# A change to a kernel

A Trainium2 kernel in raw Bass. Each change is traced through the code before it is run; then its result is given, and at the end why.

## The inputs

From the reference program:

~~~python
kernel_name = 'mk_metaformer_d2_conv_nhwc256_r4_8f92ba'
~~~

The reference program's inputs, by name, type and shape:

~~~text
x: float32 [4, 16, 16, 64]
L0_conv_Wq: float32 [64, 64]
L0_conv_Wk: float32 [64, 64]
L0_conv_Wv: float32 [64, 64]
L0_conv_w_lr: float32 [64]
L0_conv_w_forget: float32 [64]
L0_conv_w_eta: float32 [64]
L0_conv_w1_0: float32 [64, 128]
L0_conv_w2_0: float32 [128, 64]
L0_conv_w1_1: float32 [64, 128]
L0_conv_w2_1: float32 [128, 64]
L0_ffn_Wr: float32 [64, 8]
L0_ffn_br: float32 [8]
L0_ffn_ln_g: float32 [8, 64]
L0_ffn_ln_b: float32 [8, 64]
L0_ffn_W1: float32 [8, 64, 256]
L0_ffn_b1: float32 [8, 256]
L0_ffn_W2: float32 [8, 256, 64]
L0_ffn_b2: float32 [8, 64]
L1_conv_w1: float32 [1, 1, 64, 16]
L1_conv_b1: float32 [1, 1, 1, 16]
L1_conv_w2: float32 [3, 3, 64, 16]
L1_conv_b2: float32 [1, 1, 1, 16]
L1_conv_w3: float32 [1, 1, 64, 1]
L1_conv_b3: float32 [1, 1, 1, 1]
L1_ffn_U_i: float32 [64, 64]
L1_ffn_V_i: float32 [64, 64]
L1_ffn_b_i: float32 [64]
L1_ffn_U_f: float32 [64, 64]
L1_ffn_V_f: float32 [64, 64]
L1_ffn_b_f: float32 [64]
L1_ffn_U_c: float32 [64, 64]
L1_ffn_V_c: float32 [64, 64]
L1_ffn_b_c: float32 [64]
L1_ffn_U_o: float32 [64, 64]
L1_ffn_V_o: float32 [64, 64]
L1_ffn_b_o: float32 [64]
~~~

## The kernel

This version passes the check below. Parts that the changes do not touch are left out, as marked.

~~~python
from contextlib import ExitStack
import concourse.bass as bass
from concourse import mybir
import numpy as np
F32 = mybir.dt.float32
ALU = mybir.AluOpType
ACT = mybir.ActivationFunctionType
AX = mybir.AxisListType.X
B, T, C, D = 4, 16, 16, 64
DE = 128
NTOK = B * T * C
NT = NTOK // 128
E, H, HC = 8, 256, 2
W = 16
S = W * W
PADW = W + 2
KAPPA = 0.044715
RT2PI = float(np.sqrt(2.0 / np.pi))
CH = 16
FILL, FILL_N = 3, 512
# ... lines 21 to 29 stand in the diff
PAIRS = (0, 2, 1, 3)
KROW = tuple((LO, HI)[k] for k in KIND)
HROW = tuple((HI, LO)[k] for k in KIND)
COL20 = tuple((slice(DE, DE + D), slice(DE + D, 2 * DE))[k] for k in KIND)
COL21 = tuple((slice(DE + D, 2 * DE), slice(DE, DE + D))[k] for k in KIND)
def wide(ap, n):
    return bass.AP(ap.tensor, ap.offset, [*ap.ap, [0, n]])
def mid(ap, n):
    return bass.AP(ap.tensor, ap.offset, [ap.ap[0], [0, n], *ap.ap[1:]])
def mid2(ap, n):
    return bass.AP(ap.tensor, ap.offset, [*ap.ap[:-1], [0, n], ap.ap[-1]])
def build(nc, i_, out):
    with ExitStack() as ctx:
        def sb(name, shape):
            return ctx.enter_context(nc.sbuf_tensor(name, shape, F32))
        names = {}
        def sem(name):
            if name not in names:
                names[name] = ctx.enter_context(nc.semaphore(name))
# ... lines 49 to 55 stand in the diff
        wr = sb("wr", [128, E])
        br = sb("br", [128, E])
        lng = sb("lng", [128, E])
# ... lines 59 to 84 left out
        xnT = sb("xnT", [128, NTOK])
        th = sb("th", [128, NT, 3])
        logit = sb("logit", [128, NT, 3])
        thx = sb("thx", [128, NT, 3, 8])
        ones = sb("ones", [128, 128])
# ... lines 90 to 93 left out
        QV = sb("QV", [128, NT, 2 * D])
        kk = sb("kk", [128, T, B, 32])
        hT = sb("hT", [128, E, HC, NTOK // 2])
        kf, vn, gram = (hT[:, n, :, :].rearrange("p a c -> p (a c)") for n in range(3))
        kf, vn = (v.rearrange("p (t b c) -> p t b c", t=T, b=B) for v in (kf, vn))
        gram = gram.rearrange("p (t d) -> p t d", t=T)
        qq = sb("qq", [128, NTOK])
# ... lines 101 to 103 left out
        WB = B * 2 * DE
        P = part(0, B, 2 * DE)
        E_ = part(WB, B, 2 * DE)
        Bn = part(2 * WB, B, 2 * DE)
        Pf = part(3 * WB, B, 2 * DE)
        Q = part(4 * WB, B, 2 * DE)
        w2T = sb("w2T", [128, B, DE])
        w1T = sb("w1T", [128, B, D])
        g0T, r0T, g1T, da1T, h1z, dz, dh1z = (sb(n, [128, B, 32]) for n in ("g0T", "r0T", "g1T", "da1T", "h1z", "dz", "dh1z"))
# ... lines 113 to 119 stand in the diff
        a_one = sb("a_one", [1, 2])
        FZ = sb("FZ", [128, 2 * DE])
        FS = sb("FS", [128, 2, DE])
        FW1 = sb("FW1", [128, 2 * DE])
# ... lines 124 to 130 stand in the diff
        XT = KK
        x2A = sb("x2A", [128, NTOK])
        t1T = sb("t1T", [128, NTOK])
# ... lines 134 to 148 left out
        halves = QV[:, :, :].rearrange("p n c -> p (n c)")
# ... lines 150 to 176 left out
        def _(sp):
            sp.dma_start(xs[:, :, :], i_["x"]).then_inc(sem("ld_x"), 16)
            for dst, key, s in ((ident[:, :], "ident", "ld_id"), (wqkv[:, :], "wqkv", "ld_a"),
                                (gmask[:, :, :], "gmask", "ld_g"), (goff[:, :], "goff", "ld_g"), (memw[:, :, :], "memw", "ld_m"),
# ... lines 181 to 192 left out
        def _(pool):
            nc.gpsimd.memset(warm[:, :], 0.0).then_inc(sem("warm"), 1)
            nc.gpsimd.memset(idle[:, :], 0.0)
            nc.gpsimd.memset(xnT[:, :], 0.0).then_inc(sem("idle"), 1)
# ... lines 197 to 202 stand in the diff
            nc.gpsimd.memset(gx[:, :, :, 0], 0.0)
            nc.gpsimd.memset(gx[:, :, :, 1], 1.0)
            nc.gpsimd.memset(gx[:, 0, :, 3], 1.0)
            nc.gpsimd.memset(gx[:, 1, :, 3], 0.0).then_inc(sem("gx_init"), 1)
            for t in (*img, *zim):
                nc.gpsimd.memset(t[:, :, :], 0.0)
            nc.gpsimd.memset(qq[:, :], 0.0).then_inc(sem("cleared"), 1)
# ... lines 210 to 232 stand in the diff
            nc.gpsimd.tensor_tensor(w1g[:, :, :], w1[:, :, :], wide(lng[:, :], 128), ALU.mult).then_inc(sem("w1g"), 1)
            pool.wait_ge(sem("f_y"), 2)
            nc.gpsimd.memset(W3, 0.0).then_inc(sem("zeros3"), 1)
            nc.gpsimd.memset(hist[:, :, :], 0.0).then_inc(sem("h_zeros"), 1)
        @block.tensor
        def _(pe):
            def busy(count, bank):
                for _ in range(count):
                    nc.tensor.matmul(bk[:, bank, 0:512], idle[:, 0:128], idle[:, 128:128 + 512], start=True, stop=True)
            def gap(place, bank, first):
                for _ in range(GAP[place]):
                    nc.tensor.matmul(bk[:, bank, first:512], idle[:, 0:128], idle[:, 128:128 + 512 - first], start=True, stop=True)
            pe.wait_ge(sem("idle"), 1)
            busy(AFTER[2], 7)
            pe.wait_ge(sem("ld_id"), 16)
            pe.wait_ge(sem("ln"), 1)
            for n in range(NT):
                ins = nc.tensor.transpose(bk[0:D, n // 4, (n % 4) * 128:(n % 4 + 1) * 128], xn[:, n, :], ident[:, :])
                if n % 4 == 3:
                    ins.then_inc(sem("xnT_ps"), 1)
            busy(AFTER[4], 7)
            pe.wait_ge(sem("ld_a"), 16)
            for n in range(NT):
# ... lines 256 to 270 stand in the diff
            pe.wait_ge(sem("kk_v"), 1)
            def a0_products(w, k, first):
                for b in PAIRS:
                    c = (b % 2) * C
                    for e in (LO, HI):
                        ins = nc.tensor.matmul(bk[e, KIND[b], c:c + C], w[KROW[b], b, e], k[KROW[b], b, 0:C],
# ... lines 277 to 293 stand in the diff
                    ins = nc.tensor.matmul(bk[32 * b:32 * b + C, 6 + t // 8, c:c + C], kk[LO, t, b, 0:C], kk[LO, t + 1, b, 0:C],
                                           start=True, stop=True, skip_group_check=True)
            ins.then_inc(sem("gram_ps"), 1)
            pe.wait_ge(sem("gates"), 1)
            busy(1, 2)
            pe.wait_ge(sem("masks"), 1)
            def pair(k):
                return slice(2 * k * C, (2 * k + 2) * C)
            for t in range(T):
                n = t + 1
                for k, r in enumerate((HI, LO)):
                    nc.tensor.matmul(bk[r, 2, pair(k)], ident[r, r], kk[r, t, 2 * k:2 * k + 2, 0:C], start=True, stop=False, skip_group_check=True)
# ... lines 306 to 309 left out
                for b in PAIRS:
                    ins = nc.tensor.matmul(bk[HROW[b], 2, b * C:(b + 1) * C], P[:, b, COL20[b]], g0T[:, b, 0:C], start=False, stop=True,
                                           skip_group_check=True)
# ... lines 313 to 319 stand in the diff
                pe.wait_ge(sem("y0"), n)
                gap(1, 0, 128)
                if t:
                    pe.wait_ge(sem("p1_new"), t)
                pe.wait_ge(sem("h1z"), n)
                for b in PAIRS:
                    c = 32 + (b % 2) * C
# ... lines 327 to 340 stand in the diff
                                           skip_group_check=True)
                ins.then_inc(sem("pred_ps"), 1)
                pe.wait_ge(sem("w2T"), n)
                for b in range(B):
                    ins = nc.tensor.transpose(bk[:, 3, b * DE:(b + 1) * DE], P[:, b, 0:DE], ident[:, :])
                ins.then_inc(sem("w1T_ps"), 1)
                pe.wait_ge(sem("dz"), n)
                for b in PAIRS:
                    c = 64 + (b % 2) * C
# ... lines 350 to 356 stand in the diff
                    ins = nc.tensor.transpose(bk[:, 6, 256 + k * DE:256 + (k + 1) * DE],
                                              tile[:, :, :].rearrange("p b c -> p (b c)"), ident[:, :])
                ins.then_inc(sem("toks_ps"), 1)
                pe.wait_ge(sem("da1T"), n)
                pe.wait_ge(sem("w1T"), n)
                for b in PAIRS:
                    ins = nc.tensor.matmul(bk[KROW[b], 2, 64 + b * C:64 + (b + 1) * C], w1T[:, b, :], da1T[:, b, 0:C],
# ... lines 364 to 371 stand in the diff
                for b in range(B):
                    nc.tensor.matmul(bk[32 * b:32 * b + C, 2, 128:128 + DE], dh1z[:, b, 0:C], w2T[:, b, :], start=True, stop=True)
                nc.tensor.transpose(bk[:, 2, 256:256 + DE], dh1z[:, :, :].rearrange("p b c -> p (b c)"), ident[:, :]).then_inc(sem("dg0_ps"), 1)
                pe.wait_ge(sem("toks"), n)
                if t:
                    pe.wait_ge(sem("E_new"), B * t)
# ... lines 378 to 389 stand in the diff
                    nc.tensor.matmul(bk[HROW[b], 4 + b, 0:DE], h1tok[r, HROW[b]], da1tok[r, :], start=True, stop=True)
                pe.wait_ge(sem("da0tok"), n)
                for b in range(B):
                    r = slice(32 * b, 32 * b + C)
                    nc.tensor.matmul(bk[KROW[b], 4 + b, 0:DE], ktok[r, :], da0tok[r, :], start=True, stop=True)
                pe.wait_ge(sem("dh1tok"), n)
                for b in range(B):
                    r = slice(32 * b, 32 * b + C)
# ... lines 398 to 403 stand in the diff
                                                   stop=True, skip_group_check=True)
                    ins.then_inc(sem("a0T"), 1)
            pe.wait_ge(sem("FZ"), 1)
            nc.tensor.matmul(bk[:, 0, 0:2 * DE], dup[:, :], FZ[:, :], start=True, stop=True).then_inc(sem("FW1_ps"), 1)
            busy(AFTER[0], 1)
            pe.wait_ge(sem("FW1"), 1)
            for n in range(2):
                nc.tensor.matmul(bk[:, 2 + n, :], FW1[:, 0:DE], qq[:, n * 512:(n + 1) * 512], start=True,
# ... lines 412 to 422 left out
            for n in range(NT):
# ... lines 424 to 427 left out
                ins = nc.tensor.matmul(bk[:, n // 4, (n % 4) * D:(n % 4 + 1) * D], h1F[:, n * 128:(n + 1) * 128], ident[:, 64:128],
# ... lines 429 to 434 left out
            for c in range(HC):
                nc.tensor.matmul(bk[:, 4 + c, 0:E], ident[:, :], b1[:, c, :], start=True, stop=False, skip_group_check=True)
            for e in range(E):
                for c in range(HC):
                    r = slice(c * D, (c + 1) * D)
                    ins = nc.tensor.matmul(bk[:, 4 + c, e:e + 1], w1[r, e, :], lnb[r, e:e + 1], start=False, stop=True,
                                           skip_group_check=True)
# ... lines 442 to 447 left out
            busy(AFTER[1], 7)
            pe.wait_ge(sem("XT"), 1)
            for n in range(NT):
                ins = nc.tensor.transpose(bk[:, 2 + n // 4, (n % 4) * 128:(n % 4 + 1) * 128], XT[:, n, :], ident[:, :])
# ... lines 452 to 460 left out
            def up_proj(g):
                if g % E == 0:
                    pe.wait_ge(sem("x2A"), 2 * (g // E + 1))
                for c in range(HC):
                    k = g * HC + c
                    r = slice(c * D, (c + 1) * D)
# ... lines 467 to 475 left out
            def down_proj(g):
                hf, e = g // E, g % E
                if e == 0:
                    nc.tensor.matmul(bk[0:D, 2 + hf, :], b2[:, :], W8T[:, hf * 512:(hf + 1) * 512], start=True, stop=False,
                                     skip_group_check=True)
                pe.wait_ge(sem("hw"), g + 1)
                for c in range(HC):
                    ins = nc.tensor.matmul(bk[c * D:(c + 1) * D, 2 + hf, :], w2[:, e, c, :], hT[:, e, c, :],
                                           start=(e == 0 and c == 1), stop=(e == E - 1), skip_group_check=True)
# ... lines 485 to 527 left out
            def taps(bank, kind, src, first, last):
                for k in range(9):
                    ins = nc.tensor.matmul(bk[:, bank, 0:S], cw[:, kind, k, :], src[:, k // 3:k // 3 + W, k % 3:k % 3 + W],
                                           start=(first and k == 0), stop=(last and k == 8), skip_group_check=True)
                return ins
            busy(AFTER[6], 0)
# ... lines 534 to 544 left out
            for g in range(2):
                pe.wait_ge(sem("rz"), g + 1)
                for c in range(2):
                    ins = nc.tensor.transpose(bk[:, 2 + g, c * 128:(c + 1) * 128], rz[g][:, c * 128:(c + 1) * 128], ident[:, :])
                ins.then_inc(sem("A3_ps"), 1)
            busy(AFTER[7], 0)
            pe.wait_ge(sem("ln"), 3)
            for c in range(2):
                for b in range(B):
                    ins = nc.tensor.transpose(bk[0:D, 4 + b // 2, (b % 2 * 2 + c) * 128:(b % 2 * 2 + c + 1) * 128], xn[:, 2 * b + c, :], ident[:, :])
            ins.then_inc(sem("t3T_ps"), 1)
            busy(AFTER[8], 7)
# ... lines 557 to 560 left out
            HALF = (slice(0, D), slice(D, 2 * D))
            def inputs_part(chunk, g):
                nc.tensor.matmul(bk[:, 3 * (chunk % 2) + g, 0:CH * B], lu[:, g, :], t3T[:, chunk * CH:(chunk + 1) * CH, :],
                                 start=True, stop=False, skip_group_check=True)
            def recurrent(s, g, k, n):
                c = s % CH * B
                return nc.tensor.matmul(bk[HALF[n], 3 * (s // CH % 2) + g, c:c + B], lvh[HALF[k], g, :], hist[HALF[k], s, :],
                                        start=False, stop=True, skip_group_check=True)
# ... lines 569 to 591 left out
            for n in range(NT):
                b, c = n // 2, n % 2
                ins = nc.tensor.transpose(bk[:, 7, n * D:(n + 1) * D], hist[0:D, 1 + c * 128:1 + (c + 1) * 128, b], ident[0:D, 0:D])
            ins.then_inc(sem("hs_ps"), 1)
        @block.scalar
        def _(act):
# ... lines 598 to 605 left out
            for n in range(2):
                act.wait_ge(sem("xnT_ps"), n + 1)
                nc.scalar.copy(xnT[0:D, n * 512:(n + 1) * 512], bk[0:D, n, :]).then_inc(sem("xnT"), 1)
            qkv = bk[:, 4:8, :].rearrange("p k (n c) -> p (k n) c", n=2)
# ... lines 610 to 623 stand in the diff
            b3 = bk[:, 3, D:]
            w1T_ps = bass.AP(b3.tensor, b3.offset, [b3.ap[0], [3 * D, 2], [DE, 2], [1, D]])
            def carried(t, bs):
                for b in bs:
                    nc.scalar.activation(Bn[:, b, :], E_[:, b, :], ACT.Copy, scale=gates[:, 0, b, t + 1:t + 2]).then_inc(sem("Bn"), 1)
            for t in range(T):
                n = t + 1
                a0 = bk[:, 0:2, 0:32].rearrange("p k (b c) -> p k b c", b=2)
                a1 = bk[:, 0:2, 32:64].rearrange("p k (b c) -> p k b c", b=2)
                def pairs(tile):
                    return tile[:, :, 0:C].rearrange("p (k b) c -> p k b c", k=2)
                if t == 0:
                    act.wait_ge(sem("pads"), 1)
# ... lines 637 to 648 stand in the diff
                nc.scalar.copy(h1z[:, :, 0:C], bk[:, 2, 0:B * C].rearrange("p (b c) -> p b c", b=B)).then_inc(sem("h1z"), 1)
                act.wait_ge(sem("t0"), n)
                nc.scalar.activation(s0[:, :, :], t0[:, :, :], ACT.Square).then_inc(sem("s0"), 1)
                act.wait_ge(sem("w2T_ps"), n)
                nc.scalar.mul(w2T[:, :, :].rearrange("p b e -> p (b e)"), bk[:, 3, :], 0.5).then_inc(sem("w2T"), 1)
                act.wait_ge(sem("a1T"), n)
                nc.scalar.activation(pairs(g1T), a1, ACT.Gelu_apprx_tanh).then_inc(sem("g1T"), 1)
# ... lines 656 to 663 stand in the diff
                    act.wait_ge(sem("E_new"), B * t - 2)
                    carried(t, (3, 2))
                act.wait_ge(sem("toks_ps"), n)
                nc.scalar.copy(toks[:, :, :], bk[:, 6:8, 256:512]).then_inc(sem("toks"), 1)
                act.wait_ge(sem("late_ps"), n)
                nc.scalar.copy(late[:, :], bk[:, 3, 192:512]).then_inc(sem("late"), 1)
                if 0 < t < T - 1:
                    act.wait_ge(sem("E_new"), B * t)
# ... lines 672 to 681 left out
            for k, dst in enumerate((c1a, c1b, c1a)):
                act.wait_ge(sem("c1_ps"), k + 1)
                nc.scalar.copy(dst[:, :], bk[0:D + 1, 2 + k % 2, 0:D + 1]).then_inc(sem("c1"), 1)
                if k == 0:
                    act.wait_ge(sem("b1e_ps"), 1)
                    nc.scalar.copy(b1e[:, :, :], bk[:, 4:6, 0:E]).then_inc(sem("b1e"), 1)
# ... lines 688 to 690 left out
            for n in range(2):
                act.wait_ge(sem("XT_ps"), n + 1)
                for c in range(2):
                    nc.scalar.copy(x2A[c * D:(c + 1) * D, n * 512:(n + 1) * 512], bk[0:D, 2 + n, :]).then_inc(sem("x2A"), 1)
# ... lines 695 to 707 left out
            for n in range(2):
                nc.scalar.copy(W8T[:, n * 512:(n + 1) * 512], bk[0:E, n, :]).then_inc(sem("W8T"), 1)
# ... lines 710 to 713 left out
            act.wait_ge(sem("ones"), 1)
            for n in range(2):
                act.wait_ge(sem("xcT_ps"), n + 1)
                nc.scalar.copy(xcT[0:D, n * 512:(n + 1) * 512], bk[0:D, 4 + n, :]).then_inc(sem("xcT"), 1)
# ... lines 718 to 728 left out
            for c in range(2):
                nc.scalar.copy(
# ... lines 731 to 733 left out
            for s in range(S):
                cols = slice(s % CH * B, (s % CH + 1) * B)
# ... lines 736 to 743 left out
        def _(dve):
            links, norms = [0], [0]
            def link(ins):
                links[0] += 1
                ins.then_inc(sem("dve"), 1)
                dve.wait_ge(sem("dve"), links[0])
            def newton(y, v, tmp):
                link(nc.vector.tensor_tensor(tmp, y, y, ALU.mult))
                link(nc.vector.scalar_tensor_tensor(tmp, tmp, -0.5, v, ALU.mult, ALU.mult))
                link(nc.vector.scalar_tensor_tensor(y, tmp, 1.5, y, ALU.add, ALU.mult))
            def rstd():
                norms[0] += 1
                dve.wait_ge(sem("std"), norms[0])
                link(nc.vector.reciprocal(sd[:, :], sd[:, :]))
                newton(sd[:, :], rs[:, :], nt[:, 0:NT])
            def norm(src, dst, eps, signal):
                for n in range(NT):
                    ins = nc.vector.bn_stats(bst[:, n, :], src[:, n, :])
                link(ins)
                for n in range(NT):
                    ins = nc.vector.bn_aggr(mv[:, n, :], bst[:, n, :])
                link(ins)
                nc.vector.tensor_scalar(rs[:, :], mv[:, :, 1], eps, None, ALU.add).then_inc(sem("var"), 1)
                nc.vector.tensor_tensor(xc[:, :, :], src, wide(mv[:, :, 0], D), ALU.subtract)
                rstd()
                ins = nc.vector.tensor_tensor(dst, xc[:, :, :], wide(sd[:, :], D), ALU.mult)
# ... lines 770 to 775 left out
            for k in range(2):
                nc.vector.tensor_copy(P[:, 2 * k:2 * k + 2, 0:DE], mid(memw[:, k, 0:DE], 2)).then_inc(sem("p_in"), 1)
                nc.vector.tensor_copy(P[:, 2 * k:2 * k + 2, DE:2 * DE], mid(memw[:, k, DE:2 * DE], 2)).then_inc(sem("p_in"), 1)
# ... lines 779 to 786 stand in the diff
            for k in range(2):
                dve.wait_ge(sem("qksq"), k + 1)
                ins = nc.vector.tensor_reduce(qkr[:, 4 * k:4 * k + 4, :], qksq[:, 4 * k:4 * k + 4, :].rearrange("p n (a c) -> p n a c", a=2),
                                              AX, ALU.add)
            link(ins)
            nc.vector.tensor_scalar(qkv2[:, :, :], qkr[:, :, :], 1e-24, None, ALU.max).then_inc(sem("qk_sq"), 1)
            dve.wait_ge(sem("qk_n"), 1)
            link(nc.vector.reciprocal(qkr[:, :, :], qkr[:, :, :]))
            newton(qkr[:, :, :], qkv2[:, :, :], nt[:, :].rearrange("p (n a) -> p n a", a=2))
            qkv = bk[:, 4:8, :].rearrange("p k (n c) -> p (k n) c", n=2)
            for k in range(2):
                r = slice(4 * k, 4 * k + 4)
                ins = nc.vector.tensor_tensor(KK[:, r, :].rearrange("p n (a c) -> p n a c", a=2), mid2(qkv[:, r, D:2 * D], 2),
                                              wide(wide(qkr[:, r, 1], 2), D), ALU.mult)
                ins.then_inc(sem("KK"), 1)
# ... lines 802 to 832 stand in the diff
                                               ALU.add).then_inc(sem("E_new"), 1)
            for t in range(T):
                n = t + 1
                a0 = bk[:, 0:2, 0:32].rearrange("p k (b c) -> p k b c", b=2)
                a1 = bk[:, 0:2, 32:64].rearrange("p k (b c) -> p k b c", b=2)
                dg1 = bk[:, 0:2, 64:96].rearrange("p k (b c) -> p k b c", b=2)
                dve.wait_ge(sem("q0"), n)
                nc.vector.scalar_tensor_tensor(four(u0), four(q0), 1.0 / KAPPA, a0, ALU.add, ALU.mult).then_inc(sem("u0"), 1)
                nc.vector.scalar_tensor_tensor(four(y0), four(q0), 1.0 / (3 * KAPPA), a0, ALU.add, ALU.mult).then_inc(sem("y0"), 1)
                if t:
                    first_weights(t)
                    if t > 1:
                        dve.wait_ge(sem("Bn"), B * (t - 1))
                    for b in (3, 2):
                        momentum(t, b)
                else:
                    dve.wait_ge(sem("gram_ps"), 1)
                    for k in range(2):
# ... lines 851 to 882 stand in the diff
            nc.vector.tensor_tensor(FS[:, 0, :], P[:, 0, C2], P[:, 1, C2], ALU.add)
            link(nc.vector.tensor_tensor(FS[:, 1, :], P[:, 2, C2], P[:, 3, C2], ALU.add))
            dve.wait_ge(sem("p1_new"), T)
            for k in range(2):
                nc.vector.tensor_tensor(FZ[KROW[2 * k], C1], P[KROW[2 * k], 2 * k, C1], P[KROW[2 * k], 2 * k + 1, C1], ALU.add)
                ins = nc.vector.tensor_tensor(FZ[HROW[2 * k], C2], P[HROW[2 * k], 2 * k, C1], P[HROW[2 * k], 2 * k + 1, C1], ALU.add)
            ins.then_inc(sem("FZ"), 1)
            nc.vector.tensor_tensor(FW2[:, 0:D], FS[:, 0, 0:D], FS[:, 1, D:2 * D], ALU.add)
            link(nc.vector.tensor_tensor(FW2[:, D:2 * D], FS[:, 0, D:2 * D], FS[:, 1, 0:D], ALU.add))
            nc.vector.tensor_scalar(FW2[:, :], FW2[:, :], 1.0 / B, None, ALU.mult).then_inc(sem("FW2"), 1)
            dve.wait_ge(sem("ld_3"), 48)
            nc.vector.tensor_scalar(sc0[:, :, 1:D], mid(w3[:, 0:D - 1], NT), 1.0, None, ALU.add)
            for n in range(2):
                dve.wait_ge(sem("f_h1_ps"), n + 1)
                nc.vector.tensor_tensor(h1F[64:128, n * 512:(n + 1) * 512], bk[64:128, 4 + n, :], qq[KROW[2 * n], n * 512:(n + 1) * 512],
                                        ALU.add).then_inc(sem("f_h1"), 1)
            for n in range(2):
# ... lines 900 to 902 left out
                link(ins)
            link(norm(xs[:, :, :], XT[:, :, D:2 * D], 1e-5, None))
            link(nc.vector.tensor_tensor(st[:, :], sd[:, :], sd[:, :], ALU.mult))
            link(nc.vector.tensor_tensor(rs[:, :], mv[:, :, 1], st[:, :], ALU.mult))
            nc.vector.tensor_scalar(rs[:, :], rs[:, :], 1e-5, None, ALU.add).then_inc(sem("var"), 1)
            rstd()
            nc.vector.tensor_tensor(XT[:, :, 0:D], XT[:, :, D:2 * D], wide(sd[:, :], D), ALU.mult).then_inc(sem("XT"), 1)
# ... lines 910 to 913 left out
            link(nc.vector.tensor_tensor(L[:, :, :], bk[:, 0, 0:NT * E].rearrange("p (n e) -> p n e", n=NT), mid(br[:, :], NT), ALU.add))
            def first_max(src, m, pick):
                link(nc.vector.tensor_reduce(m[:, :], src[:, :, :], AX, ALU.max))
                link(nc.vector.tensor_tensor(eq[:, :, :], src[:, :, :], wide(m[:, :], E), ALU.is_equal))
                flat = "p n e -> p (n e)"
                link(nc.vector.tensor_tensor_scan(cum[:, :, :].rearrange(flat), notfirst[:, :], eq[:, :, :].rearrange(flat),
                                                  0.0, ALU.mult, ALU.add))
                link(nc.vector.scalar_tensor_tensor(pick[:, :, :], cum[:, :, :], 1.0, eq[:, :, :], ALU.is_equal, ALU.mult))
            first_max(L, m1, pick1)
            link(nc.vector.scalar_tensor_tensor(L2[:, :, :], pick1[:, :, :], -3.0e38, L[:, :, :], ALU.mult, ALU.add))
# ... lines 924 to 927 left out
            link(nc.vector.tensor_scalar(p1[:, :], p1[:, :], 0.5, 0.5, ALU.mult, ALU.add))
            link(nc.vector.tensor_tensor(pick1[:, :, :], pick1[:, :, :], wide(p1[:, :], E), ALU.mult))
            link(nc.vector.tensor_tensor(pick2[:, :, :], pick2[:, :, :], wide(p2[:, :], E), ALU.mult))
            nc.vector.tensor_tensor(W8[:, :, :], pick1[:, :, :], pick2[:, :, :], ALU.add).then_inc(sem("W8"), 1)
            link(nc.vector.tensor_tensor(pick3[:, :], ident[:, 0:E], ident[:, 32:32 + E], ALU.add))
            link(nc.vector.tensor_tensor(pick3[:, :], pick3[:, :], ident[:, 64:64 + E], ALU.add))
            nc.vector.tensor_copy(sel.rearrange("p (e m) -> p e m", e=E), wide(pick3[:, :], 128)).then_inc(sem("sel"), 1)
# ... lines 935 to 942 left out
            def split(n):
                cols = slice(n * 512, (n + 1) * 512)
                dve.wait_ge(sem("W8T"), n + 1)
                link(nc.vector.tensor_copy(W3[0:E, cols], W8T[:, cols]))
                link(nc.vector.tensor_tensor(rest[32:32 + E, cols], W8T[:, cols], W3[0:E, cols], ALU.subtract))
                link(nc.vector.tensor_copy(W3[32:32 + E, cols], rest[32:32 + E, cols]))
# ... lines 949 to 951 left out
            def add_back(hf):
                dve.wait_ge(sem("back"), hf + 1)
                link(nc.vector.tensor_tensor(xs[:, 4 * hf:4 * hf + 4, :], xs[:, 4 * hf:4 * hf + 4, :],
                                             bk[:, 2 + hf, 0:4 * D].rearrange("p (n d) -> p n d", n=4), ALU.add))
            for g in range(2 * E):
                dve.wait_ge(sem("hT"), (g + 1) * HC)
                dve.wait_ge(sem("spread"), g + 1)
                nc.vector.tensor_tensor(hT[:, g % E, :, :], hT[:, g % E, :, :], mid(bk[:, g % 2, :], HC), ALU.mult).then_inc(sem("hw"), 1)
# ... lines 960 to 971 left out
            for k, (need, bank) in enumerate(((1, 0), (2, 0), (3, 1))):
# ... lines 973 to 975 left out
            for g in range(2):
# ... lines 977 to 980 left out
                link(ins)
            link(nc.vector.tensor_tensor(prod[:, :, 1:D + 1], A3[:, :, :], mid(w3[:, :], NT), ALU.mult))
            link(nc.vector.tensor_reduce(st[:, :], prod[:, :, 1:D + 1], AX, ALU.add))
            link(nc.vector.tensor_scalar(prod[:, :, 0:1], wide(st[:, :], 1), -1.0, b3n[:, 0:1], ALU.mult, ALU.add))
            link(nc.vector.tensor_tensor_scan(scanned[:, :, :].rearrange("p n d -> p (n d)"), sc0[:, :, :].rearrange("p n d -> p (n d)"),
                                              prod[:, :, :].rearrange("p n d -> p (n d)"), 0.0, ALU.mult, ALU.subtract))
            link(nc.vector.tensor_tensor(xs[:, :, :], xs[:, :, :], scanned[:, :, 0:D], ALU.add))
# ... lines 988 to 1012 left out
def layouts(a):
    f = np.float32
    x = np.asarray(a["x"], f)
    o = {"x": np.ascontiguousarray(x.reshape(NT, 128, D).transpose(1, 0, 2))}
# ... lines 1017 to 1023 stand in the diff
    o["goff"] = np.repeat(off[None, :], 128, axis=0)
    w10, w11, w20, w21 = (np.asarray(a["L0_conv_" + k]) for k in ("w1_0", "w1_1", "w2_0", "w2_1"))
    kinds = [np.concatenate([np.concatenate(rows, axis=0), *cols], axis=1)
             for rows, cols in (((w10, w11), (w20, w21)), ((w11, w10), (w21, w20)))]
    o["memw"] = np.stack(kinds, axis=1)
    o["wr"] = np.asarray(a["L0_ffn_Wr"])
    o["br"] = np.repeat(np.asarray(a["L0_ffn_br"])[None, :], 128, axis=0)
    o["lng"] = np.tile(np.asarray(a["L0_ffn_ln_g"]).T, (2, 1))
    o["lnb"] = np.tile(np.asarray(a["L0_ffn_ln_b"]).T, (2, 1))
    o["w1"] = np.asarray(a["L0_ffn_W1"]).reshape(E, D, HC, 128).transpose(2, 1, 0, 3).reshape(128, E, 128)
    o["b1"] = np.asarray(a["L0_ffn_b1"]).reshape(E, HC, 128).transpose(2, 1, 0)
    o["w2"] = np.asarray(a["L0_ffn_W2"]).reshape(E, HC, 128, D).transpose(2, 0, 1, 3)
    o["b2"] = np.asarray(a["L0_ffn_b2"])
    nf = np.ones((128, NT, E), f)
    nf[:, :, 0] = 0.0
    o["notfirst"] = nf.reshape(128, NT * E)
    w1, b1 = np.asarray(a["L1_conv_w1"])[0, 0], np.asarray(a["L1_conv_b1"])[0, 0, 0]
    ps = np.zeros((4, D + 1, D + 1), f)
    for g in range(4):
        ps[g] = np.eye(D + 1, dtype=f)
        ps[g][:, 16 * g:16 * g + 16] = np.concatenate([w1, b1[None, :]], axis=0)
    o["c1p"] = ps.transpose(2, 0, 1)
    o["c1last"] = ps[3]
    w2 = np.asarray(a["L1_conv_w2"]).reshape(9, D, 16).transpose(1, 0, 2)
    cw = np.zeros((6, B, 32, 9, B, 2, 16), f)
# ... lines 1049 to 1061 left out
    o["cb2"] = np.tile(np.asarray(a["L1_conv_b2"]).reshape(16), 8)[:, None]
    o["w3"] = np.repeat(np.asarray(a["L1_conv_w3"]).reshape(1, D), 128, axis=0)
    o["b3"] = np.repeat(np.asarray(a["L1_conv_b3"]).reshape(1, 1), 128, axis=0)
    lu = np.stack([np.concatenate([a["L1_ffn_U_" + g], np.asarray(a["L1_ffn_b_" + g])[None]], axis=0) for g in "cio"], axis=1)
    o["lu"] = np.tile(lu, (1, 1, 2))
    o["lv"] = np.tile(np.stack([np.asarray(a["L1_ffn_V_" + g]) for g in "cio"], axis=1), (2, 1, 1))
    return {k: np.ascontiguousarray(v) for k, v in o.items()}
def kernel(**inputs):
# ... lines 1070 to 1080 left out
    return np.ascontiguousarray(got.transpose(1, 0, 2)).reshape(B, T, C, D)
~~~

## The check

Each version is built for the chip and then run in the instruction-level simulator with its race detector on. The run must end, and the outputs must be finite and agree with the reference within bounds. A version can fail by a data race, a semaphore race, a deadlock, NaN or inf, wrong values, a read of memory that it has not written, or a refusal by the build. The simulator fills memory that was never written with NaN and refuses most reads of bytes that still belong to an earlier tile. The race detector takes semaphore waits and drains, with what follows from them, as order. Queue order serves between TensorE's matmuls and transposes, except in the row-tile case below; on another engine it does not order a compute instruction's write after an earlier compute instruction's read, whatever the distance. It also counts as data races, when nothing orders them, two engines on one PSUM bank and 32-partition quadrant, reads included; two matmuls from different row tiles of one tiling mode into one bank and quadrant; and two Pool instructions in which different Q7 cores both read or both write the same 16 partitions, the cores being counted from each operand's start partition. A wait on an engine's compute instruction covers its earlier compute instructions. Most reads of SBUF or PSUM bytes last written under another tensor's name are refused, padding included.

## Change 1, to the kernel above

~~~diff
--- before.py
+++ after.py
@@ -21,9 +21,9 @@
 FILL_LAST = 256
 INPUT_STEPS = (2, 6, 10)
 LEAD = 6
-AFTER = (8, 14, 12, 14, 2, 20, 4, 39, 6)
-GAP = (3, 2)
-QKV = 3 * D + 3
+AFTER = (8, 14, 12, 11, 2, 20, 4, 39, 6)
+GAP = (1, 1)
+QKV = 2 * D + 3
 TP = T
 LO, HI = slice(0, D), slice(D, 2 * D)
 KIND = (0, 0, 1, 1)
@@ -49,7 +49,7 @@
             return names[name]
         bk = ctx.enter_context(nc.psum_tensor("bk", [128, 8, 512], F32))
         ident = sb("ident", [128, 128])
-        wqkv = sb("wqkv", [128, QKV])
+        wqkv = sb("wqkv", [128, QKV + D])
         gmask = sb("gmask", [128, 3, 8])
         goff = sb("goff", [128, 3])
         memw = sb("memw", [128, 2, 2 * DE])
@@ -113,7 +113,7 @@
         toks = sb("toks", [128, 2, 2 * DE])
         g1tok, dtok, g0tok, h1tok = (toks[:, n // 2, n % 2 * DE:(n % 2 + 1) * DE] for n in range(4))
         late = sb("late", [128, D + 2 * DE])
-        ktok, r0tok, da1tok = late[:, 0:D], late[:, D:D + DE], late[:, D + DE:]
+        ktok, da1tok, r0tok = late[:, 0:D], late[:, D:D + DE], late[:, D + DE:]
         dh1tok = sb("dh1tok", [128, DE])
         da0tok = sb("da0tok", [128, DE])
         q0, u0, t0, s0, q1, u1, t1g, s1, x1 = (sb(n, [128, B, C]) for n in ("q0", "u0", "t0", "s0", "q1", "u1", "t1g", "s1", "x1"))
@@ -124,7 +124,6 @@
         FW2 = sb("FW2", [128, DE])
         fold = sb("fold", [128, D])
         dup = sb("dup", [128, 128])
-        swap = sb("swap", [128, 128])
         g0F = KK[:, :, :].rearrange("p n c -> p (n c)")
         g1F = QV[:, :, :].rearrange("p n c -> p (n c)")
         h1F = qksq[:, :, :].rearrange("p n c -> p (n c)")
@@ -197,6 +196,8 @@
             pool.wait_ge(sem("ln"), 1)
             for t in (g0T, r0T, g1T, da1T, h1z, dz, dh1z):
                 nc.gpsimd.memset(t[:, :, :], 0.0)
+            for k in range(2):
+                nc.gpsimd.memset(QV[:, 4 * k:4 * k + 4, HROW[2 * k]], 0.0).then_inc(sem("QV_zeros"), 1)
             nc.gpsimd.memset(kk[:, :, :, C:], 0.0)
             nc.gpsimd.memset(Bn[:, :, :], 0.0).then_inc(sem("pads"), 1)
             nc.gpsimd.memset(sc0[:, :, :], 0.0)
@@ -210,23 +211,28 @@
             def decayed(dst, src, t, cols):
                 return nc.gpsimd.tensor_tensor(dst[:, :, cols], src[:, :, cols], wide(gates[:, 1, :, t], DE), ALU.mult)
             C1, C2 = slice(0, DE), slice(DE, 2 * DE)
+            pool.wait_ge(sem("th"), 1)
+            pool.wait_ge(sem("ld_g"), 32)
+            nc.gpsimd.tensor_tensor(thx[:, :, :, :], wide(th[:, :, :], 8), mid(gmask[:, :, :], NT), ALU.mult).then_inc(sem("thx"), 1)
             pool.wait_ge(sem("gates"), 1)
             pool.wait_ge(sem("kk_a"), 1)
             pool.wait_ge(sem("kk_v"), 1)
             nc.gpsimd.tensor_tensor(kf[:, 1:T, :, :], kk[:, 1:T, :, 0:C],
                                     wide(gates[:, 1, :, 0:T - 1].rearrange("p b t -> p t b"), C), ALU.mult).then_inc(sem("k_decayed"), 1)
             pool.wait_ge(sem("p_in"), 4)
-            decayed(Q, P, 0, C2).then_inc(sem("Q2"), 1)
-            decayed(Q, P, 0, C1).then_inc(sem("Q1"), 1)
+            decayed(Q, P, 0, C2).then_inc(sem("Q"), 1)
+            decayed(Q, P, 0, C1).then_inc(sem("Q"), 1)
             for t in range(1, T):
                 pool.wait_ge(sem("p2_new"), t)
                 decayed(Pf, P, t, C2).then_inc(sem("Pf"), 1)
                 pool.wait_ge(sem("p1_new"), t)
                 decayed(Pf, P, t, C1).then_inc(sem("Pf"), 1)
-                pool.wait_ge(sem("E_new"), B * t)
+                pool.wait_ge(sem("E_new"), B * t - 2)
                 pool.wait_ge(sem("Pf"), 2 * t)
-                nc.gpsimd.tensor_tensor(Q[:, :, C2], Pf[:, :, C2], E_[:, :, C2], ALU.add).then_inc(sem("Q2"), 1)
-                nc.gpsimd.tensor_tensor(Q[:, :, C1], Pf[:, :, C1], E_[:, :, C1], ALU.add).then_inc(sem("Q1"), 1)
+                for bs in (slice(2, 4), slice(0, 2)):
+                    if bs.start == 0:
+                        pool.wait_ge(sem("E_new"), B * t)
+                    nc.gpsimd.tensor_tensor(Q[:, bs, :], Pf[:, bs, :], E_[:, bs, :], ALU.add).then_inc(sem("Q"), 1)
             nc.gpsimd.memset(h1F[0:D, :], 0.0).then_inc(sem("h1F_zeros"), 1)
             nc.gpsimd.memset(xcT[:, :], 1.0).then_inc(sem("ones"), 1)
             pool.wait_ge(sem("ld_w1"), 64)
@@ -256,15 +262,30 @@
                 if n % 4 == 0:
                     pe.wait_ge(sem("xnT"), n // 4 + 1)
                 ins = nc.tensor.matmul(bk[:, 4 + n // 2, (n % 2) * 256:(n % 2) * 256 + QKV],
-                                       xnT[:, n * 128:(n + 1) * 128], wqkv[:, :], start=True, stop=True)
+                                       xnT[:, n * 128:(n + 1) * 128], wqkv[:, 0:QKV], start=True, stop=True)
                 if n % 2 == 1:
                     ins.then_inc(sem("qkv_ps"), 1)
+            for k in range(2):
+                r = (HI, LO)[k]
+                nc.tensor.matmul(bk[r, 3, :], wqkv[:, QKV:], xnT[:, k * 512:(k + 1) * 512], start=True, stop=True).then_inc(sem("vT_ps"), 1)
             busy(AFTER[3], 0)
             for k in range(2):
                 pe.wait_ge(sem("KK"), k + 1)
                 for n in range(4 * k, 4 * k + 4):
                     ins = nc.tensor.transpose(bk[:, k, (n % 4) * 128:(n % 4 + 1) * 128], KK[:, n, :], ident[:, :])
                 ins.then_inc(sem("kkT_ps"), 1)
+            pe.wait_ge(sem("QV_zeros"), 2)
+            for k in range(2):
+                pe.wait_ge(sem("QV"), k + 1)
+                for n in range(4 * k, 4 * k + 4):
+                    ins = nc.tensor.transpose(bk[:, 4 + k, (n % 4) * 128:(n % 4 + 1) * 128], QV[:, n, :], ident[:, :])
+            ins.then_inc(sem("qT_ps"), 1)
+            pe.wait_ge(sem("thx"), 1)
+            pe.wait_ge(sem("ones128"), 1)
+            nc.tensor.matmul(bk[:, 2, 0:NT * 24], ones[:, :], thx[:, :, :, :].rearrange("p n g j -> p (n g j)"), start=True,
+                             stop=True).then_inc(sem("gate_ps"), 1)
+            busy(1, 6)
+            busy(1, 7)
             pe.wait_ge(sem("p_in"), 4)
             pe.wait_ge(sem("pads"), 1)
             pe.wait_ge(sem("kk_a"), 1)
@@ -277,17 +298,6 @@
                                                start=first and b % 2 == 0, stop=True, skip_group_check=True)
                 return ins
             a0_products(P, kk[:, 0, :, :], True).then_inc(sem("a0T"), 1)
-            pe.wait_ge(sem("thx"), 1)
-            pe.wait_ge(sem("ones128"), 1)
-            nc.tensor.matmul(bk[:, 2, 0:NT * 24], ones[:, :], thx[:, :, :, :].rearrange("p n g j -> p (n g j)"), start=True,
-                             stop=True).then_inc(sem("gate_ps"), 1)
-            pe.wait_ge(sem("QV"), 4)
-            pe.wait_ge(sem("th"), 1)
-            for n in range(NT):
-                ins = nc.tensor.transpose(bk[:, 3 + n // 4 * 2, (n % 4) * 128:(n % 4 + 1) * 128], QV[:, n, :], ident[:, :])
-            ins.then_inc(sem("qvT_ps"), 1)
-            busy(1, 6)
-            busy(1, 7)
             for t in range(T - 1):
                 for b in range(B):
                     c = t % 8 * B * C + b * C
@@ -313,7 +323,6 @@
                 ins.then_inc(sem("h1_ps"), 1)
                 if t == 0:
                     pe.wait_ge(sem("vn"), 2)
-                    pe.wait_ge(sem("qq"), 2)
                 for b in range(B):
                     ins = nc.tensor.transpose(bk[:, 3, b * DE:(b + 1) * DE], P[:, b, DE:2 * DE], ident[:, :])
                 ins.then_inc(sem("w2T_ps"), 1)
@@ -327,14 +336,14 @@
                     for e in (LO, HI):
                         ins = nc.tensor.matmul(bk[e, KIND[b], c:c + C], P[HROW[b], b, e], h1z[HROW[b], b, 0:C], start=True, stop=True)
                 ins.then_inc(sem("a1T"), 1)
+                for k, r in enumerate((HI, LO)):
+                    nc.tensor.matmul(bk[r, 2, pair(k)], ident[r, r], vn[r, t, 2 * k:2 * k + 2, :], start=False, stop=False, skip_group_check=True)
                 if t:
                     pe.wait_ge(sem("E_new"), B * t - 3)
                 else:
                     pe.wait_ge(sem("gram"), 2)
                 for k, tile in enumerate((g0T, h1z)):
                     nc.tensor.transpose(bk[:, 7, 256 + k * DE:256 + (k + 1) * DE], tile[:, :, :].rearrange("p b c -> p (b c)"), ident[:, :])
-                for k, r in enumerate((HI, LO)):
-                    nc.tensor.matmul(bk[r, 2, pair(k)], ident[r, r], vn[r, t, 2 * k:2 * k + 2, :], start=False, stop=False, skip_group_check=True)
                 pe.wait_ge(sem("g1T"), n)
                 for b in PAIRS:
                     ins = nc.tensor.matmul(bk[HROW[b], 2, b * C:(b + 1) * C], P[:, b, COL21[b]], g1T[:, b, 0:C], start=False, stop=True,
@@ -350,7 +359,9 @@
                     for e in (LO, HI):
                         ins = nc.tensor.matmul(bk[e, KIND[b], c:c + C], w2T[HROW[b], b, e], dz[HROW[b], b, 0:C], start=True, stop=True)
                 ins.then_inc(sem("dg1_ps"), 1)
-                nc.tensor.matmul(bk[:, 2, 64:64 + B * C], swap[:, :], dz[:, :, 0:C], start=True, stop=False, skip_group_check=True)
+                for k, (r, o) in enumerate(((HI, LO), (LO, HI))):
+                    nc.tensor.matmul(bk[o, 2, 64 + 2 * k * C:64 + (2 * k + 2) * C], ident[r, r], dz[r, 2 * k:2 * k + 2, 0:C], start=True,
+                                     stop=False, skip_group_check=True)
                 if t:
                     pe.wait_ge(sem("E_new"), B * t - 2)
                 for k, tile in enumerate((g1T, dz)):
@@ -364,8 +375,9 @@
                                            start=False, stop=True, skip_group_check=True)
                 ins.then_inc(sem("dh1_ps"), 1)
                 nc.tensor.transpose(bk[:, 3, 192:256], kk[LO, t, :, :].rearrange("p b c -> p (b c)"), ident[LO, LO])
-                pe.wait_ge(sem("r0T"), n)
-                for k, tile in enumerate((r0T, da1T)):
+                for k, tile in enumerate((da1T, r0T)):
+                    if k:
+                        pe.wait_ge(sem("r0T"), n)
                     ins = nc.tensor.transpose(bk[:, 3, 256 + k * DE:256 + (k + 1) * DE], tile[:, :, :].rearrange("p b c -> p (b c)"), ident[:, :])
                 ins.then_inc(sem("late_ps"), 1)
                 pe.wait_ge(sem("dh1z"), n)
@@ -378,12 +390,6 @@
                 for b in range(B):
                     r = slice(32 * b, 32 * b + C)
                     nc.tensor.matmul(bk[:, 4 + b, COL21[b]], g1tok[r, :], dtok[r, HROW[b]], start=True, stop=True)
-                if n < T:
-                    if t == 0:
-                        pe.wait_ge(sem("k_decayed"), 1)
-                    a0_products(P, kf[:, n, :, :], True)
-                    if t:
-                        a0_products(E_, kk[:, n, :, :], False)
                 pe.wait_ge(sem("late"), n)
                 for b in range(B):
                     r = slice(32 * b, 32 * b + C)
@@ -398,6 +404,11 @@
                     ins = nc.tensor.matmul(bk[:, 4 + b, COL20[b]], g0tok[r, :], dh1tok[r, KROW[b]], start=True, stop=True)
                 ins.then_inc(sem("grads"), 1)
                 if n < T:
+                    if t == 0:
+                        pe.wait_ge(sem("k_decayed"), 1)
+                    a0_products(P, kf[:, n, :, :], True)
+                    if t:
+                        a0_products(E_, kk[:, n, :, :], False)
                     for k, rows in enumerate((LO, HI)):
                         for e in (LO, HI):
                             ins = nc.tensor.matmul(bk[e, k, 0:32], da0tok[rows, e], gram[rows, t, 32 * k:32 * k + 32], start=False,
@@ -610,14 +621,17 @@
             for k in range(2):
                 act.wait_ge(sem("qkv_ps"), 2 * k + 2)
                 nc.scalar.activation(qksq[:, 4 * k:4 * k + 4, :], qkv[:, 4 * k:4 * k + 4, 0:2 * D], ACT.Square).then_inc(sem("qksq"), 1)
-            nc.scalar.copy(logit[:, :, :], qkv[:, :, 3 * D:QKV]).then_inc(sem("logit"), 1)
-            for k in range(2):
-                nc.scalar.copy(QV[:, 4 * k:4 * k + 4, HROW[2 * k]], qkv[:, 4 * k:4 * k + 4, 2 * D:3 * D]).then_inc(sem("QV"), 1)
+            nc.scalar.copy(logit[:, :, :], qkv[:, :, 2 * D:QKV]).then_inc(sem("logit"), 1)
             act.wait_ge(sem("qk_sq"), 1)
             nc.scalar.activation(qkr[:, :, :], qkv2[:, :, :], ACT.Sqrt).then_inc(sem("qk_n"), 1)
             table(ACT.Gelu_apprx_tanh)
             act.wait_ge(sem("logit"), 1)
             nc.scalar.activation(th[:, :, :], logit[:, :, :], ACT.Tanh, scale=0.5).then_inc(sem("th"), 1)
+            for k in range(2):
+                h = HROW[2 * k]
+                act.wait_ge(sem("vT_ps"), k + 1)
+                nc.scalar.mul(vn[h, :, 2 * k:2 * k + 2, :].rearrange("p t b c -> p b t c"),
+                              bk[h, 3, :].rearrange("p (b t c) -> p b t c", b=2, t=T), -1.0).then_inc(sem("vn"), 1)
             act.wait_ge(sem("kkT_ps"), 1)
             nc.scalar.copy(kk[:, :, 0:2, 0:C].rearrange("p t b c -> p b t c"),
                            bk[:, 0, :].rearrange("p (b t c) -> p b t c", b=2, t=T)).then_inc(sem("kk_a"), 1)
@@ -637,12 +651,6 @@
                 act.wait_ge(sem("a0T"), n)
                 nc.scalar.activation(pairs(g0T), a0, ACT.Gelu_apprx_tanh).then_inc(sem("g0T"), 1)
                 nc.scalar.activation(pairs(q0), a0, ACT.Square).then_inc(sem("q0"), 1)
-                if t == 0:
-                    act.wait_ge(sem("qvT_ps"), 1)
-                    for k in range(2):
-                        h = HROW[2 * k]
-                        nc.scalar.mul(vn[h, :, 2 * k:2 * k + 2, :].rearrange("p t b c -> p b t c"),
-                                      bk[h, 3 + 2 * k, :].rearrange("p (b t c) -> p b t c", b=2, t=T), -1.0).then_inc(sem("vn"), 1)
                 act.wait_ge(sem("u0"), n)
                 nc.scalar.activation(t0[:, :, :], u0[:, :, :], ACT.Tanh, scale=RT2PI * KAPPA).then_inc(sem("t0"), 1)
                 act.wait_ge(sem("h1_ps"), n)
@@ -656,8 +664,6 @@
                 nc.scalar.activation(pairs(q1), a1, ACT.Square).then_inc(sem("q1"), 1)
                 act.wait_ge(sem("u1"), n)
                 nc.scalar.activation(t1g[:, :, :], u1[:, :, :], ACT.Tanh, scale=RT2PI * KAPPA).then_inc(sem("t1"), 1)
-                act.wait_ge(sem("t1"), n)
-                nc.scalar.activation(s1[:, :, :], t1g[:, :, :], ACT.Square).then_inc(sem("s1"), 1)
                 act.wait_ge(sem("w1T_ps"), n)
                 nc.scalar.copy(w1T[:, :, :].rearrange("p (k j) e -> p k j e", k=2), w1T_ps).then_inc(sem("w1T"), 1)
                 if 0 < t < T - 1:
@@ -779,8 +785,6 @@
             nc.vector.memset(og[:, :], 0.0)
             nc.vector.memset(ones[:, :], 1.0).then_inc(sem("ones128"), 1)
             dve.wait_ge(sem("ld_id"), 16)
-            nc.vector.tensor_copy(swap[:, 0:D], ident[:, D:2 * D])
-            nc.vector.tensor_copy(swap[:, D:2 * D], ident[:, 0:D])
             for k in range(2):
                 nc.vector.tensor_tensor(dup[:, k * D:(k + 1) * D], ident[:, 0:D], ident[:, D:2 * D], ALU.add)
             nc.vector.tensor_tensor(fold[:, :], ident[:, 0:D], ident[:, D:2 * D], ALU.add).then_inc(sem("masks"), 1)
@@ -802,31 +806,28 @@
             def unit_q(k):
                 r = slice(4 * k, 4 * k + 4)
                 return nc.vector.tensor_tensor(QV[:, r, KROW[2 * k]], qkv[:, r, 0:D], wide(qkr[:, r, 0], D), ALU.mult)
-            unit_q(0).then_inc(sem("QV"), 1)
+            for k in range(2):
+                unit_q(k).then_inc(sem("QV"), 1)
             dve.wait_ge(sem("pads"), 1)
             dve.wait_ge(sem("kkT_ps"), 2)
             nc.vector.tensor_copy(kk[:, :, 2:4, 0:C].rearrange("p t b c -> p b t c"),
                                   bk[:, 1, :].rearrange("p (b t c) -> p b t c", b=2, t=T)).then_inc(sem("kk_v"), 1)
-            dve.wait_ge(sem("ld_g"), 32)
-            dve.wait_ge(sem("th"), 1)
-            nc.vector.tensor_tensor(thx[:, :, :, :], wide(th[:, :, :], 8), mid(gmask[:, :, :], NT), ALU.mult).then_inc(sem("thx"), 1)
-            unit_q(1).then_inc(sem("QV"), 1)
             dve.wait_ge(sem("gate_ps"), 1)
             nc.vector.tensor_tensor(gates[:, :, :, :].rearrange("p g b t -> p g (b t)").rearrange("p g (n j) -> p g n j", j=8),
                                     bk[:, 2, 0:NT * 24].rearrange("p (n g j) -> p g n j", n=NT, g=3), wide(wide(goff[:, :], NT), 8),
                                     ALU.add).then_inc(sem("gates"), 1)
-            dve.wait_ge(sem("qvT_ps"), 1)
+            dve.wait_ge(sem("qT_ps"), 1)
             dve.wait_ge(sem("cleared"), 1)
             for k in range(2):
-                nc.vector.tensor_copy(qq[KROW[2 * k], k * 512:(k + 1) * 512], bk[KROW[2 * k], 3 + 2 * k, :]).then_inc(sem("qq"), 1)
+                nc.vector.tensor_copy(qq[KROW[2 * k], k * 512:(k + 1) * 512], bk[KROW[2 * k], 4 + k, :]).then_inc(sem("qq"), 1)
             C1, C2 = slice(0, DE), slice(DE, 2 * DE)
-            y0, z0, y1, z1 = (bk[:, 4, 256 + 64 * n:256 + 64 * (n + 1)].rearrange("p (b c) -> p b c", b=B) for n in range(4))
+            y0, z0, v1, z1 = (bk[:, 4, 256 + 64 * n:256 + 64 * (n + 1)].rearrange("p (b c) -> p b c", b=B) for n in range(4))
             h1_ps = bk[:, 2, 0:64].rearrange("p (b c) -> p b c", b=B)
             dh1_ps = bk[:, 2, 64:128].rearrange("p (b c) -> p b c", b=B)
             def four(tile):
                 return tile.rearrange("p (k b) c -> p k b c", k=2)
             def first_weights(t):
-                dve.wait_ge(sem("Q1"), t)
+                dve.wait_ge(sem("Q"), 2 * t)
                 nc.vector.tensor_tensor(P[:, :, C1], Q[:, :, C1], bk[:, 4:8, C1], ALU.add).then_inc(sem("p1_new"), 1)
             def momentum(t, b):
                 nc.vector.scalar_tensor_tensor(E_[:, b, :], bk[:, 4 + b, 0:2 * DE], gates[:, 0, b, t:t + 1], Bn[:, b, :], ALU.mult,
@@ -851,32 +852,30 @@
                         nc.vector.tensor_copy(gram[:, 8 * k:8 * k + 8, :], bk[:, 6 + k, :].rearrange("p (t d) -> p t d", t=8)).then_inc(sem("gram"), 1)
                 dve.wait_ge(sem("q1"), n)
                 nc.vector.scalar_tensor_tensor(four(u1), four(q1), 1.0 / KAPPA, a1, ALU.add, ALU.mult).then_inc(sem("u1"), 1)
-                nc.vector.scalar_tensor_tensor(four(y1), four(q1), 1.0 / (3 * KAPPA), a1, ALU.add, ALU.mult).then_inc(sem("y1"), 1)
+                nc.vector.scalar_tensor_tensor(v1, q1[:, :, :], 1.0 / (3 * KAPPA), g1T[:, :, 0:C], ALU.add, ALU.mult).then_inc(sem("v1"), 1)
                 dve.wait_ge(sem("pred_ps"), n)
                 nc.vector.tensor_tensor(dz[:, :, 0:C], h1_ps, wide(gates[:, 2, :, t], C), ALU.mult).then_inc(sem("dz"), 1)
-                dve.wait_ge(sem("s0"), n)
-                dve.wait_ge(sem("y0"), n)
-                link(nc.vector.scalar_tensor_tensor(z0, s0[:, :, :], -1.0, y0, ALU.add, ALU.mult))
-                nc.vector.scalar_tensor_tensor(r0T[:, :, 0:C], z0, -3 * KAPPA * RT2PI, t0[:, :, :], ALU.mult, ALU.add).then_inc(sem("r0T"), 1)
-                dve.wait_ge(sem("s1"), n)
-                dve.wait_ge(sem("y1"), n)
-                link(nc.vector.scalar_tensor_tensor(z1, s1[:, :, :], -1.0, y1, ALU.add, ALU.mult))
-                link(nc.vector.scalar_tensor_tensor(x1[:, :, :], z1, -3 * KAPPA * RT2PI, t1g[:, :, :], ALU.mult, ALU.add))
+                dve.wait_ge(sem("t1"), n)
+                dve.wait_ge(sem("v1"), n)
+                link(nc.vector.scalar_tensor_tensor(z1, t1g[:, :, :], -1.0, v1, ALU.add, ALU.mult))
+                link(nc.vector.scalar_tensor_tensor(x1[:, :, :], z1, -6 * KAPPA * RT2PI, t1g[:, :, :], ALU.mult, ALU.add))
                 dve.wait_ge(sem("dg1_ps"), n)
                 nc.vector.scalar_tensor_tensor(da1T[:, :, 0:C].rearrange("p (k b) c -> p k b c", k=2), four(x1), 1.0, dg1, ALU.add,
                                                ALU.mult).then_inc(sem("da1T"), 1)
-                if t:
-                    momentum(t, 1)
+                dve.wait_ge(sem("s0"), n)
+                link(nc.vector.scalar_tensor_tensor(z0, s0[:, :, :], -1.0, y0, ALU.add, ALU.mult))
+                nc.vector.scalar_tensor_tensor(r0T[:, :, 0:C], z0, -3 * KAPPA * RT2PI, t0[:, :, :], ALU.mult, ALU.add).then_inc(sem("r0T"), 1)
                 dve.wait_ge(sem("dh1_ps"), n)
                 nc.vector.tensor_copy(dh1z[:, :, 0:C], dh1_ps).then_inc(sem("dh1z"), 1)
                 if t:
-                    momentum(t, 0)
+                    for b in (1, 0):
+                        momentum(t, b)
                 dve.wait_ge(sem("dg0_ps"), n)
                 dve.wait_ge(sem("late"), n)
                 nc.vector.scalar_tensor_tensor(da0tok[:, :], r0tok, 1.0, bk[:, 2, 128:128 + DE], ALU.add, ALU.mult).then_inc(sem("da0tok"), 1)
                 nc.vector.tensor_copy(dh1tok[:, :], bk[:, 2, 256:256 + DE]).then_inc(sem("dh1tok"), 1)
                 dve.wait_ge(sem("grads"), n)
-                dve.wait_ge(sem("Q2"), n)
+                dve.wait_ge(sem("Q"), 2 * n)
                 nc.vector.tensor_tensor(P[:, :, C2], Q[:, :, C2], bk[:, 4:8, C2], ALU.add).then_inc(sem("p2_new"), 1)
             first_weights(T)
             dve.wait_ge(sem("p2_new"), T)
@@ -1017,7 +1016,7 @@
     o["ident"] = np.eye(128, dtype=f)
     pad = ((0, 128 - D), (0, 0))
     gate_w = np.stack([a["L0_conv_w_eta"], a["L0_conv_w_forget"], a["L0_conv_w_lr"]], axis=1)
-    o["wqkv"] = np.pad(np.concatenate([a["L0_conv_Wq"], a["L0_conv_Wk"], a["L0_conv_Wv"], gate_w], axis=1), pad)
+    o["wqkv"] = np.pad(np.concatenate([a["L0_conv_Wq"], a["L0_conv_Wk"], gate_w, a["L0_conv_Wv"]], axis=1), pad)
     lr = -0.1 * 2.0 / (C * D)
     scale, off = np.array([0.5 / C, -0.5 / C, lr * 0.5 / C], f), np.array([0.5, 0.5, lr * 0.5], f)
     o["gmask"] = np.kron(np.eye(8, dtype=f), np.ones((16, 1), f))[:, None, :] * scale[None, :, None]
~~~

### Trace

1. Hunks in order.
 - Constants: AFTER[3] 14→11, GAP (1,1), QKV 195→131.
 - `wqkv` becomes [128, QKV+D], still 195 wide.
 - `late` views: da1tok now precedes r0tok.
 - `swap` is removed.
 - Pool: zeros for QV halves (sem QV_zeros); `thx` moves here; Q is added by batch halves under one sem `Q`.
 - PE: V goes straight into bank 3 (vT_ps). QV transposes move to banks 4 and 5 (qT_ps). The gate matmul moves earlier. The `qq` wait goes. The vn matmuls, the dz swap, the late transposes and a0_products are reordered or rewritten.
 - ACT: `vn` is read from bank 3 before the loop; s1 is dropped.
 - DVE: both unit_q run together; `qq` is read from banks 4 and 5; v1 replaces y1; momentum(1) moves; the y0 wait goes.
 - Layout: gate columns come before V.

2. Layout and V. `wqkv[:, 0:QKV]` is q, k, gates (131 columns), and logit reads `2 * D:QKV`, 3 columns. `wqkv[:, QKV:]` is the 64 columns of V. For k=0 the output is bk[HI,3,:] from tokens 0..511 (b=0,1); ACT reads h=HROW[0]=HI. For k=1 both sides use LO. The later w2T transposes into bank 3 sit behind `pe.wait_ge(sem("vn"), 2)`. Consistent.

3. Is all of QV written before its transpose? unit_q(k) writes the KROW[2k] columns and Pool zeroes HROW[2k]. PE waits QV_zeros 2 and QV k+1, so every byte is covered.

4. Do the transposes into banks 4 and 5 overwrite live qkv? Readers of banks 4 and 5 are ACT's squares and logit copy, then DVE's KK and unit_q(0). ACT's qk_n increment comes after the logit copy, DVE waits for it, and PE waits QV. unit_q(1) reads only banks 6 and 7, and PE's busy there follows QV 2. Ordered.

5. Semaphore Q. Two increments come from the initial decays and two per trip. first_weights(1) waits 2; after trip 1 the value is 4, and p2 at n=2 waits 4; at n=16 it waits 32 = 2+2·15. E_new B*t-2 covers b=3,2, the slice 2:4 taken first. Pool's Q writes at trip t follow p2_new t and p1_new t, DVE's last Q reads. E_ rewritten by momentum(t+1) follows first_weights(t+1), whose Q wait covers Pool's reads. Closed by `dve.wait_ge(sem("Q"), 2 * t)`.

6. dz swap. dz[HI, 0:2] goes to LO columns 64:96 and dz[LO, 2:4] to HI columns 96:128, so the two row tiles write different quadrants. The other halves of bk[:,2,64:128] are no longer written, while dh1z copies all partitions and the dg0 matmul contracts all 128. What stands there? `busy(1, 2)` after `gates` multiplies zeros over bank 2, columns 0:512, and no printed later write in the loop puts nonzero data in those halves. They stay zero, so the values agree.

7. v1. Old: (t²-1)(q1+1/(3κ))a1 times -3κ. New: (t-1)(q1+1/(3κ))g1 with g1 = a1(1+t)/2, times -6κ. Equal. g1T precedes q1 on ACT and DVE waits q1. The z0 read of y0 is covered by the v1 wait, since v1 follows y0 on DVE.

8. late. The copy of columns 192:512 gives k (64), da1 (128), r0 (128), matching the new views. r0T is produced before DVE waits dh1_ps, and PE's wait for it follows the dh1 increment, so there is no cycle. PE needs QV before DVE waits kkT_ps or gate_ps, and Pool's thx needs only th and ld_g. No deadlock there.

9. a0_products moved after grads: it writes banks 0 and 1, whose readers (u0, y0, u1, da1T, the ACT gelus and squares) finish before the da1T and late waits passed earlier in the trip. P's first half is rewritten only after q0 of the next trip, which follows a0T.

10. The new location read by `qq`. DVE executes `tensor_copy(qq[KROW[2 * k], ...], bk[KROW[2 * k], 4 + k, :])`. For k=0 this reads partitions 0..63 of bank 4, columns 0..511. The old code read banks 3 and 5. `y0` is bk[:,4,256:320], and DVE writes it at t=0. The overlap is partitions 0..63, columns 256..319: a read followed by a write on the same DVE queue. Does a wait separate them?

11. The DVE waits between the k=0 copy and the y0 write: only `dve.wait_ge(sem("q0"), n)` with n=1 (the lines between are definitions and views). q0's first increment is ACT after `act.wait_ge(sem("a0T"), 1)`. ACT's earlier waits are vT_ps, kkT_ps and pads, none raised after qq. PE's first a0T follows QV, QV_zeros, thx, ones128, p_in, pads, kk_a and kk_v. The last DVE event among these is kk_v, issued before the qq copies. `gates` is also before them, and PE waits for it only after a0T. Nothing feeding q0=1 implies that the qq copy has finished. u0 between the two is merely another queued instruction.

12. Would a removed wait have helped? `pe.wait_ge(sem("qq"), 2)` stood after h1, later than a0T, so it guarded bank 3 reuse, not y0. The old DVE path needed no guard because bank 4 was not read by qq. The Trainium skill warns that the per-op pipeline flush on the Vector engine is not a visibility fence, and the check does not take queue order on DVE for a write after an earlier read, whatever the distance.

13. Neighbours. v1 and z1 share bank 4 too, but a1T follows `pe.wait_ge(sem("y0"), n)`, an event later than qq, so q1 orders them. The k=1 copy reads bank 5, whose next writer is PE's gradients, also behind y0. Only y0 at t=0 is exposed.

14. Weighing: values, counts and progress all hold in the printed lines. The one open place is the first y0 write against the qq read of bank 4, unordered on every run. The forecast is that the race detector reports a data race on PSUM bank 4 at t=0.

Verdict before the run: it fails with a data race (chance of passing: 10 in 100).

### Result

The version failed with a data race.

~~~text
RaceCondition: Single-core race (core 0)
WRITE(bk) without proper synchronization with prior op READ(bk) which is DVE instruction #46, but this WRITE is only synchronized with DVE instructions through #44.
Prior Instruction I-7574 : DVE TensorCopy wait:S[cleared]>=1 out=[dt.float32@qq_set:[[1024, 64], [1, 512]]] in=[dt.float32@bk_set+2048:[[4096, 64], [1, 512]]]  update:S[qq]++1
Current Instruction I-7578 : DVE TensorScalarPtr out=[dt.float32@bk_set+2304:[[4096, 128], [1, 64]]] in=[dt.float32@q0_set:[[64, 128], [1, 64]], 7.454620000745463, dt.float32@bk_set:[[4096, 128], [512, 2], [1, 32]]] op0=AluOpType.add reverse0=False op1=AluOpType.mult reverse1=False apply_transpose=False is_tensor_scalar_addr=False is_scalar_tensor_tensor=True is_tensor_tensor_scan=False negate_second_output=False  update:S[y0]++1
~~~

## Trying a fix

Steps 10 and 11 found this: READ #46 is the k=0 `qq` copy (I-7574, bk_set+2048, bank 4); the WRITE is trip 0's `y0` (I-7578, bk_set+2304), synchronized only through #44. A wait for both copies must stand before the loop.

~~~diff
--- before.py
+++ after.py
@@ -821,4 +821,5 @@
             for k in range(2):
                 nc.vector.tensor_copy(qq[KROW[2 * k], k * 512:(k + 1) * 512], bk[KROW[2 * k], 4 + k, :]).then_inc(sem("qq"), 1)
+            dve.wait_ge(sem("qq"), 2)
             C1, C2 = slice(0, DE), slice(DE, 2 * DE)
             y0, z0, v1, z1 = (bk[:, 4, 256 + 64 * n:256 + 64 * (n + 1)].rearrange("p (b c) -> p b c", b=B) for n in range(4))
~~~

Both increments of `qq` come from the two copies just issued, so a count of 2 is reached and covers both bank reads before `y0` is written. The copies depend on `qT_ps` and `cleared`, neither of which needs the loop, so no cycle arises. The remaining risk is a second fault in the reordered trips that this race hid; the printed counts and bank orders of those trips hold, which makes a pass likely. Chance of passing: 88 in 100.

The patched version passed the check.

The run confirms that the wait for both copies closes the race and that no other fault fails the check; the patched version was not run on a chip. It cures the fault that the check names and keeps the change whole. "must stand before the loop" is false: a wait inside trip 0 before `y0` also orders them, and a count of 1 covers the k=0 copy. No other printed place needs mending.

## Why change 1 failed

The deciding rule comes from the check: queue order does not order a write after an earlier read on this engine; a semaphore wait that covers the read does. Before the change, the reads of bank 4 by the `KK` product and `unit_q(0)` stood ahead of `kk_v`, for which the TensorEngine waits before `a0T`, so the wait on `q0` covered them.

On a chip, likely only the checker objects (not run). By the skill's model of held instructions, the k=1 copy starts in another quadrant (`HI` after `LO`), so it starts only when the k=0 copy has finished, and `y0` comes later in the strict FIFO.

The trace in hindsight. Steps 10 and 11 decided it, and the result confirms their finding. Step 11 is false in "ACT's earlier waits are vT_ps, kkT_ps and pads": the printed code also waits on `xnT_ps`, `qkv_ps`, `qk_sq` and `logit`, and some earlier lines of that engine are left out. None of the printed ones follows the `qq` copies, so its conclusion stands. Step 6 on the zeroed halves rests on printed lines only; the patched version, which keeps that code, settles its values for the check, along with the counts of step 5 and the algebra of step 7.

To carry over. When a read is moved to other bytes, such as a copy out of PSUM to another bank, look for later writes to those bytes, by the same engine too unless it is the TensorEngine, and check that a semaphore wait or a drain that covers the read, directly or through a chain, stands before the first such write; a wait whose chain reaches back only to an earlier instruction does not count for this checker.
